# A change to a kernel

A Trainium2 kernel in raw Bass. Each change is traced through the code before it is run; then its result is given, and at the end why.

## The kernel

This version passes the check below. Parts that the changes do not touch are left out, as marked.

~~~python
from contextlib import ExitStack
import concourse.bass as bass
from concourse import mybir
F32 = mybir.dt.float32
I32 = mybir.dt.int32
BF16 = mybir.dt.bfloat16
ALU = mybir.AluOpType
ACT = mybir.ActivationFunctionType
AX = mybir.AxisListType
P = 128
NEG = -9.0e15
EPS = 1e-5
# ... lines 13 to 19 left out
def scope(nc, ctx):
    def sb(name, shape, dt=F32):
        return ctx.enter_context(nc.sbuf_tensor(name, shape, dt))
    def ps(name, shape, dt=F32):
        return ctx.enter_context(nc.psum_tensor(name, shape, dt))
    def sem(name):
        return ctx.enter_context(nc.semaphore(name))
# ... lines 27 to 123 left out
    solve(eng, [dict(w, cand=w["round_cand"])], n_seg, HALVINGS[1], EXTRACTIONS[1])
# ... lines 125 to 136 left out
    eng.match_replace(out=w["work"][:, :], in_to_replace=w["hit8"][:, :], in_values=src, imm_value=BIG_E)
# ... lines 138 to 221 left out
def layer0(nc, d, dims, H, ident):
    N, NP, T = dims
    PAIRS = T // 2
    CH = 512
    SEG = (128, 32)
    SEGS = [-(-NP // g) for g in SEG]
    NC = -(-NP // CH)
# ... lines 229 to 233 left out
    with ExitStack() as ctx:
        sb, ps, sem = scope(nc, ctx)
# ... lines 236 to 239 left out
        adj = [sb(f"adj{i}", [P, NP]) for i in range(2)]
# ... lines 241 to 244 left out
        rowmax, negmax, inv_sum, inv_kept = ([w[n] for w in works] for n in ("rowmax", "negmax", "inv_sum", "inv_kept"))
# ... lines 246 to 250 left out
        gate = sb("gate", [P, 1])
# ... lines 252 to 258 left out
        tr = [ps(f"tr{i}", [P, CH]) for i in range(2)]
# ... lines 260 to 263 left out
        loaded = sem("l0_loaded")
        consts, zeroed = sem("l0_consts"), sem("l0_zeroed")
        adj_loaded = [sem(f"l0_adj_loaded{i}") for i in range(2)]
        adj_free = sem("l0_adj_free")
# ... lines 268 to 274 left out
        tr_ready = sem("l0_tr_ready")
# ... lines 276 to 280 left out
        inv_ready = sem("l0_inv_ready")
# ... lines 282 to 292 left out
        def seq(step, p, slot):
            return (p + step * PAIRS) * 2 + slot
        def over_pairs(eng, pair):
            with eng.Fori(0, (PAIRS - 1) // 2) as pp:
                pair(pp * 2, 0, False)
                pair(pp * 2 + 1, 1, False)
            for p in range((PAIRS - 1) // 2 * 2, PAIRS):
                pair(p, p % 2, p + 1 == PAIRS)
        def chunk(step, p, slot, c):
            return step * STEP_CH + PROJ + (p * 2 + slot) * NC + c
        with nc.Block() as block:
# ... lines 304 to 363 left out
                    def pair(p, b, last):
                        add_self(p, 0)
                        add_self(p, 1)
                        if not last:
                            give_q(p + 1, 0)
                            give_q(p + 1, 1)
                        give_rows(p, 0)
                        give_rows(p, 1)
                        give_attended(p, 0)
                        give_attended(p, 1)
# ... lines 374 to 377 left out
            def _(eng):
# ... lines 379 to 384 left out
                for step in range(2):
                    xf = XR[0] if step == 0 else XR[2]
                    xa = XR[0] if step == 0 else XR[1]
                    def project(which, lhsT, rhs, c):
                        n = step * STEP_CH + which * NC + c
                        eng.wait_ge(lg_free, n + 1)
                        eng.matmul(lg[n % 2][0:DA, 0:rhs.shape[1]], lhsT, rhs, start=True, stop=True)\
                           .then_inc(lg_ready, 1)
                    def logits(p, k):
                        eng.wait_ge(qs_ready, seq(step, p, k) + 1)
                        for c in range(NC):
                            n = chunk(step, p, k, c)
                            bank = chunk(step, 0, k, c) % 2
                            sl = cols(c, N)
                            eng.wait_ge(lg_free, n + 1)
                            eng.matmul(lg[bank][:, 0:sl.stop - sl.start], qs[k][:, :], kT[:, sl],
                                       start=True, stop=True).then_inc(lg_ready, 1)
                        eng.drain()
                        eng.sem_inc(qs_free, 1)
                    def rows(p, k):
                        eng.wait_ge(adj_loaded[k], (p + step * PAIRS + 1) * 16)
                        eng.wait_ge(rawR_ready, seq(step, p, k) + 1)
                        for j in range(T):
                            mm = eng.matmul(accR[:, :], adj[k][:, j * P:(j + 1) * P], xf[:, j, :],
# ... lines 409 to 416 left out
                    def attend(p, b, k):
                        t = seq(step, p, k)
                        eng.wait_ge(w_ready, t + 1)
                        def turn(c):
                            sl = cols(c)
                            for j in range(sl.start // P, sl.stop // P):
                                o = j * P - sl.start
                                mm = eng.transpose(tr[(k * NC + c) % 2][:, o:o + P],
                                                   e[b][k][:, j * P:(j + 1) * P], ident[:, :])
                            mm.then_inc(tr_ready, 1)
                        turn(0)
                        for c in range(NC):
# ... lines 429 to 433 left out
                            sl = cols(c)
                            for j in range(sl.start // P, sl.stop // P):
                                o = j * P - sl.start
                                mm = eng.matmul(accA[:, :], wT[(k * NC + c) % 2][:, o:o + P], xa[:, j, 0:P],
# ... lines 438 to 454 left out
                    def pair(p, b, last):
                        rows(p, 0)
                        rows(p, 1)
                        if not last:
                            logits(p + 1, 0)
                            logits(p + 1, 1)
                        rows_transposed(p, 0)
                        rows_transposed(p, 1)
                        for k in range(2):
                            attend(p, b, k)
                            update(p, k)
# ... lines 466 to 478 left out
            def _(eng):
                eng.sem_inc(lg_free, 2)
                for copied in (rawR_ready, xTR_ready, zs_ready, rowA_ready):
                    eng.sem_inc(copied, 1)
                for step in range(2):
                    def project(which, dst, c):
                        n = step * STEP_CH + which * NC + c
                        eng.wait_ge(lg_ready, n + 1)
                        sl = cols(c)
                        eng.activation(dst[:, sl], lg[n % 2][0:DA, 0:sl.stop - sl.start], ACT.Copy)\
                           .then_inc(lg_free, 1)
                    def copy_logits(p, b, k):
                        for c in range(NC):
                            sl = cols(c, N)
                            eng.wait_ge(lg_ready, chunk(step, p, k, c) + 1)
                            eng.activation(e[b][k][:, sl], lg[chunk(step, 0, k, c) % 2][:, 0:sl.stop - sl.start],
                                           ACT.Copy).then_inc(lg_free, 1)
                    def exps(p, b, k):
                        eng.wait_ge(negmax_ready, seq(step, p, k) + 1)
                        eng.activation(e[b][k][:, 0:N], e[b][k][:, 0:N], ACT.Exp, bias=negmax[k][:, :],
                                       accum_out=works[k]["total"][:, :])
# ... lines 500 to 503 left out
                    def copy_rows(p, k):
                        t = seq(step, p, k)
                        eng.wait_ge(accR_ready, t + 1)
                        eng.activation(rawR[k][:, :], accR[:, :], ACT.Copy).then_inc(rawR_ready, 1)
                    def copy_rows_transposed(p, k):
                        t = seq(step, p, k)
                        eng.wait_ge(xtR_ready, t + 1)
                        eng.activation(xTR[k][:, :], xt[:, 0, :], ACT.Copy).then_inc(xTR_ready, 1)
                    def copy_attended(p, k):
                        t = seq(step, p, k)
                        for c in range(NC):
                            sl = cols(c)
                            n = t * NC + c
                            eng.wait_ge(tr_ready, n + 1)
                            eng.wait_ge(wT_free, n + 1)
                            eng.activation(wT[(k * NC + c) % 2][:, 0:sl.stop - sl.start],
                                           tr[(k * NC + c) % 2][:, 0:sl.stop - sl.start],
                                           ACT.Copy).then_inc(wT_ready, 1)
# ... lines 522 to 525 left out
                        eng.activation(xTA[k][:, :], xt[:, 1, :], ACT.Copy).then_inc(xTA_ready, 1)
                        eng.wait_ge(z_ready, t + 1)
                        eng.activation(zs[k][:, :], zp[:, :], ACT.Copy).then_inc(zs_ready, 1)
                    def pair(p, b, last):
# ... lines 530 to 550 left out
            def _(eng):
                flag = eng.alloc_register("open_flag")
# ... lines 553 to 565 left out
                for step in range(2):
                    def tops(p, b, k):
                        eng.wait_ge(lg_free, 2 + chunk(step, p, k, NC - 1) + 1)
# ... lines 569 to 575 left out
                    def select(p, b, k):
                        top_p_select(eng, works[k], e[b][k][:, :], NP, flag, regs)
                        eng.reciprocal(inv_kept[k][:, :], works[k]["kept"][:, :]).then_inc(w_ready, 1)
                    def pair(p, b, last):
                        eng.wait_ge(e_ready, seq(step, p, 1) + 1)
                        start_search(eng, works, SEGS[step], HALVINGS[step], EXTRACTIONS[step])
                        spread_flags(eng, works)
                        select(p, b, 0)
                        for r in range(2):
                            eng.wait_ge(sum_ready, seq(step, p, r) + 1)
                            eng.reciprocal(inv_sum[r][:, :], rawR[r][:, P:P + 1]).then_inc(inv_ready, 1)
                        if not last:
                            tops(p + 1, 1 - b, 0)
                            tops(p + 1, 1 - b, 1)
                        select(p, b, 1)
# ... lines 591 to 593 left out
def layernorm_rows(eng, x, sq, stat, rstd, std_ready, var_ready, turn, T):
# ... lines 595 to 606 left out
    eng.tensor_scalar(stat[:, :], stat[:, :], 1.0 / P, EPS, ALU.mult, ALU.add).then_inc(var_ready, 1)
    eng.wait_ge(std_ready, turn)
# ... lines 609 to 616 left out
def normalize(nc, d, dims, H):
    N, NP, T = dims
    with ExitStack() as ctx:
        sb, ps, sem = scope(nc, ctx)
        X = sb("ln_x", [P, T, P])
# ... lines 622 to 626 left out
        loaded, var_ready, std_ready = sem("ln_loaded"), sem("ln_var_ready"), sem("ln_std_ready")
        with nc.Block() as block:
            @block.sync
            def _(eng):
                eng.dma_start(X[:, :, :], d["x_rows"]).then_inc(loaded, 16)
                eng.dma_start(g[:, :], d["ln_g"].partition_broadcast(P)).then_inc(loaded, 16)
                eng.dma_start(b[:, :], d["ln_b"].partition_broadcast(P)).then_inc(loaded, 16)
            @block.scalar
            def _(eng):
                roots(eng, stat, std_ready, var_ready, 2)
            @block.vector
            def _(eng):
                def over_tiles(v):
                    return v[:, :].unsqueeze(1).to_broadcast([P, T, P])
                layernorm_rows(eng, H, sq, stat, rstd, std_ready, var_ready, 1, T)
                eng.wait_ge(loaded, 48)
                eng.tensor_tensor(H[:, :, :], H[:, :, :], over_tiles(g), ALU.mult)
                eng.drain()
                eng.tensor_tensor(H[:, :, :], H[:, :, :], over_tiles(b), ALU.add)
                eng.drain()
                eng.tensor_tensor(H[:, :, :], H[:, :, :], X[:, :, :], ALU.add)
                eng.drain()
                layernorm_rows(eng, H, sq, stat, rstd, std_ready, var_ready, 2, T)
def graph_sums(nc, d, dims, H, ident, diag, epm, negs):
    N, NP, T = dims
    HEADS = 3
    BUFS = 4
    with ExitStack() as ctx:
        sb, ps, sem = scope(nc, ctx)
# ... lines 656 to 658 left out
        adj = [sb(f"g_adj{i}", [P, NP]) for i in range(BUFS)]
        pos = [sb(f"pos{i}", [P, NP], BF16) for i in range(2)]
        neg = [sb(f"neg{i}", [P, NP], BF16) for i in range(2)]
        dblock = [sb(f"dblock{i}", [P, P]) for i in range(2)]
        dsum = [sb(f"dsum{i}", [P, 1]) for i in range(2)]
        WT = sb("gat_WT_s", [P, HEADS, P])
        av = sb("gat_a_s", [P, HEADS, 2])
        V = sb("V", [P, 3, HEADS])
# ... lines 667 to 678 left out
        loaded = sem("g_loaded")
        adj_loaded = [sem(f"g_adj_loaded{i}") for i in range(BUFS)]
        adj_free = sem("g_adj_free")
# ... lines 682 to 689 left out
        NC = -(-T // 4)
# ... lines 691 to 696 left out
        with nc.Block() as block:
            @block.sync
            def _(eng):
                eng.dma_start(WT[:, :, :], d["gat_WT"]).then_inc(loaded, 16)
                eng.dma_start(av[:, :, :], d["gat_a"]).then_inc(loaded, 16)
                def load(r, q):
                    t = r * BUFS + q
                    eng.wait_ge(adj_free, t + 1)
                    eng.dma_start(adj[q][:, :], d["adjT"][bass.ds(t * P, P), :]).then_inc(adj_loaded[q], 16)
                over_tiles(eng, load)
                eng.wait_ge(sums_copied, T + 2)
                eng.dma_start(d["nsT"], nsT[:, :]).then_inc(stored, 16)
                eng.wait_ge(stored, 16)
            @block.tensor
            def _(eng):
                eng.sem_inc(adj_free, BUFS)
                eng.sem_inc(mask_free, 2)
                for c in range(NC):
                    if c >= 2:
                        eng.wait_ge(hT_ready, c - 1)
                    for j in range(4 * c, min(4 * c + 4, T)):
                        mm = eng.transpose(tp[c % 2][:, (j % 4) * P:(j % 4 + 1) * P], H[:, j, :], ident[:, :])
                    mm.then_inc(hT_turned, 1)
                eng.wait_ge(loaded, 32)
                for h in range(HEADS):
                    mm = eng.matmul(vp[:, h, :], WT[:, h, :], av[:, h, :], start=True, stop=True)
                mm.then_inc(v_summed, 1)
                eng.wait_ge(hT_ready, NC)
                eng.wait_ge(v_ready, 1)
                for j in range(T):
                    mm = eng.matmul(yp[:, j, :], hT[:, j * P:(j + 1) * P], V[:, :, :].rearrange("p a b -> p (a b)"),
                                    start=True, stop=True)
                mm.then_inc(y_summed, 1)
                eng.wait_ge(y_ready, 1)
                eng.wait_ge(ones_ready, 1)
                def tile(r, q):
# ... lines 733 to 735 left out
                    for j in range(T):
                        mm = eng.matmul(sp[k], H[:, j, :], adj[q][:, j * P:(j + 1) * P],
                                        start=(j == 0), stop=(j == T - 1))
                    mm.then_inc(adj_free, 1)
                    for j in range(T):
                        sl = slice(j * P, (j + 1) * P)
# ... lines 742 to 751 left out
            def _(eng):
                eng.sem_inc(sums_copied, 2)
                for c in range(NC):
                    n = min(512, NP - c * 512)
                    eng.wait_ge(hT_turned, c + 1)
                    eng.activation(hT[:, c * 512:c * 512 + n], tp[c % 2][:, 0:n], ACT.Copy).then_inc(hT_ready, 1)
# ... lines 758 to 767 left out
            def _(eng):
                eng.memset(ones[:, :], 1.0).then_inc(ones_ready, 1)
                eng.wait_ge(v_summed, 1)
                for part in range(3):
                    mm = eng.tensor_copy(V[:, part, :], vp[:, :, part % 2])
                mm.then_inc(v_ready, 1)
# ... lines 774 to 782 left out
                eng.tensor_tensor(y0[:, :, :], y1[:, :, :], Y[:, :, 1, :], ALU.subtract)
                eng.drain()
                eng.tensor_copy(Y[:, :, 2, :], y0[:, :, :]).then_inc(y_ready, 1)
                def masks(r, q):
                    t, k = r * BUFS + q, q % 2
                    eng.wait_ge(adj_loaded[q], (r + 1) * 16)
                    block_ = adj[q][:, bass.ds(t * P, P)]
                    eng.tensor_tensor(dblock[k][:, :], block_, ident[:, :], ALU.mult)
                    eng.drain()
                    eng.tensor_tensor(block_, block_, dblock[k][:, :], ALU.subtract)
                    eng.tensor_reduce(dsum[k][:, :], dblock[k][:, :], AX.X, ALU.add)
                    eng.drain()
                    eng.tensor_copy(diag[:, bass.ds(t, 1)], dsum[k][:, :])
                    eng.wait_ge(mask_free, t + 1)
                    eng.tensor_scalar(pos[k][:, :], adj[q][:, :], 0.0, None, ALU.is_gt)
                    eng.tensor_scalar(neg[k][:, :], adj[q][:, :], 0.0, None, ALU.is_lt)
                    eng.drain()
                    eng.sem_inc(mask_ready, 1)
                over_tiles(eng, masks)
                eng.wait_ge(sums_copied, T + 2)
                eng.tensor_tensor(esum[:, :, :], raw[:, :, 0:6], raw[:, :, 6:12], ALU.add)
                eng.drain()
# ... lines 805 to 822 stand in the diff
        W = sb("gat_W_s", [P, HEADS, P])
        dblock = sb("a_dblock", [P, P])
# ... lines 825 to 850 stand in the diff
        acc_ready = sem("a_acc_ready")
        rows_ready = sem("a_rows_ready")
        rt_ready = sem("a_rt_ready")
# ... lines 854 to 1012 stand in the diff
                regs = [eng.alloc_register(f"neg_group{q}") for q in range(4)]
                eng.memset(w["flags"][:, :], 0.0)
                eng.drain()
# ... lines 1016 to 1071 stand in the diff
        ones = sb("ones_all", [P, P])
        O = sb("O", [P, T, P])
        sq = sb("o_sq", [P, T, P])
        stat = sb("o_stat", [P, T])
        rstd = sb("o_rstd", [P, T])
        h = [sb(f"h_pair{b}", [P, 2, P]) for b in range(2)]
        sT = [[sb(f"sT{g}{b}", [P, 2, P]) for b in range(2)] for g in range(2)]
# ... lines 1079 to 1083 left out
        tp = ps("o_tp", [P, 2, P])
        gp = ps("o_gp", [P, G, 4 * P])
        loaded, ones_ready = sem("o_loaded"), sem("o_ones_ready")
# ... lines 1087 to 1095 left out
        def in_pairs(make, eng):
            with eng.Fori(0, PAIRS // 2) as pp:
                make(pp * 2, 0)
                make(pp * 2 + 1, 1)
            if PAIRS % 2:
                make(PAIRS - 1, (PAIRS - 1) % 2)
        with nc.Block() as block:
            @block.sync
            def _(eng):
                for g, name in enumerate(("edge", "node")):
                    eng.dma_start(Wi[g][:, :], d[f"{name}_WihT"]).then_inc(loaded, 16)
                    eng.dma_start(Wh[g][:, :], d[f"{name}_WhhT"]).then_inc(loaded, 16)
                eng.wait_ge(ones_ready, 1)
                for g, name in enumerate(("edge", "node")):
                    eng.dma_start(bias[g][0:1, 0:3 * P], d[f"{name}_bih"]).then_inc(loaded, 16)
# ... lines 1111 to 1116 stand in the diff
                   .then_inc(stored, 16)
                if N % P:
                    eng.dma_start(d["out"][whole * P:N, :], H[0:N % P, whole, :]).then_inc(stored, 16)
                eng.wait_ge(stored, 32 if N % P else 16)
# ... lines 1121 to 1127 stand in the diff
                    eng.tensor_copy(sT[0][b][:, :, :].rearrange("p a b -> p (a b)"), nsT[:, bass.ds(p * 2 * P, 2 * P)])
                    eng.tensor_copy(sT[1][b][:, :, :].rearrange("p a b -> p (a b)"), gsT[:, bass.ds(p * 2 * P, 2 * P)])
                    eng.drain()
                    eng.sem_inc(tiles_ready, 1)
# ... lines 1132 to 1138 stand in the diff
                    for k in range(2):
                        mm = eng.transpose(tp[:, k, :], h[b][:, k, :], ident[:, :])
                    mm.then_inc(tp_ready, 1)
                    RZ, NN = slice(0, 2 * P), slice(2 * P, 3 * P)
                    eng.wait_ge(hT_ready, p + 1)
                    for k in range(2):
                        eng.wait_ge(gates_used, p * 2 + k + 1)
                        for g in range(2):
                            out = gp[:, k * 2 + g, :]
                            rzp, inp, hnp = out[:, 0:2 * P], out[:, 2 * P:3 * P], out[:, 3 * P:4 * P]
                            eng.matmul(rzp, ones[:, :], bias[g][:, 0:2 * P], start=True, stop=False)
                            eng.matmul(rzp, sT[g][b][:, k, :], Wi[g][:, RZ], start=False, stop=False)
                            eng.matmul(rzp, hTt[:, k, :], Wh[g][:, RZ], start=False, stop=True)
                            eng.matmul(inp, ones[:, :], bias[g][:, 2 * P:3 * P], start=True, stop=False)
                            eng.matmul(inp, sT[g][b][:, k, :], Wi[g][:, NN], start=False, stop=True)
                            eng.matmul(hnp, ones[:, :], bias[g][:, 3 * P:4 * P], start=True, stop=False)
                            mm = eng.matmul(hnp, hTt[:, k, :], Wh[g][:, NN], start=False, stop=True)
                        mm.then_inc(gates_summed, 1)
                in_pairs(sums, eng)
            @block.scalar
            def _(eng):
                def gates(p, b):
                    eng.wait_ge(tp_ready, p + 1)
                    eng.activation(hTt[:, :, :], tp[:, :, :], ACT.Copy).then_inc(hT_ready, 1)
                    eng.wait_ge(mixed, p + 1)
                    for k in range(2):
                        G2 = slice(k * 2, k * 2 + 2)
                        eng.wait_ge(gates_summed, p * 2 + k + 1)
                        eng.activation(rz[:, G2, :], gp[:, G2, 0:2 * P], ACT.Sigmoid).then_inc(rz_ready, 1)
                        eng.wait_ge(arg_ready, p * 2 + k + 1)
                        eng.activation(new[:, G2, :], arg[:, G2, :], ACT.Sigmoid, scale=2.0).then_inc(new_ready, 1)
                in_pairs(gates, eng)
                roots(eng, stat, std_ready, var_ready, 1)
            @block.vector
            def _(eng):
# ... lines 1174 to 1180 left out
                def states(p, b):
# ... lines 1182 to 1200 left out
                    eng.tensor_tensor(O[:, bass.ds(p * 2, 2), :], mix[:, 0:G:2, :], mix[:, 1:G:2, :], ALU.add)
# ... lines 1202 to 1205 left out
                eng.tensor_tensor(O[:, :, :], O[:, :, :], diag[:, :].unsqueeze(2).to_broadcast([P, T, P]), ALU.mult)
                eng.drain()
                eng.tensor_tensor(H[:, :, :], H[:, :, :], O[:, :, :], ALU.add)
                eng.drain()
                layernorm_rows(eng, H, sq, stat, rstd, std_ready, var_ready, 1, T)
                eng.sem_inc(normed, 1)
def program(nc, d, dims):
    N, NP, T = dims
    with ExitStack() as ctx:
        sb, ps, sem = scope(nc, ctx)
        H = sb("H", [P, T, P])
        ident = sb("ident", [P, P])
        layer0(nc, d, dims, H, ident)
        normalize(nc, d, dims, H)
        diag = sb("diag", [P, T])
# ... lines 1221 to 1229 stand in the diff
    import numpy as np
    import concourse.bacc as bacc
    from concourse.bass_utils import run_bass_kernel_spmd
    c = np.ascontiguousarray
    N, D = x.shape
    T = -(-N // P)
    T += T % 2
    NP = T * P
    rows = np.concatenate([x] + [x[-1:]] * (NP - N), axis=0)
    adj_rows = np.zeros((NP, NP), adj.dtype)
    adj_rows[:N, :N] = adj
    arrays = {
        "x_rows": rows,
        "x_t": c(rows.T),
        "adj": adj_rows,
        "adjT": c(adj_rows.reshape(T, P, T, P).transpose(0, 3, 2, 1)).reshape(NP, NP),
# ... lines 1246 to 1251 left out
        "edge_bih": L1_gnn_edge_bih.reshape(1, -1), "edge_bhh": L1_gnn_edge_bhh.reshape(1, -1),
        "node_WihT": c(L1_gnn_node_Wih.T), "node_WhhT": c(L1_gnn_node_Whh.T),
        "node_bih": L1_gnn_node_bih.reshape(1, -1), "node_bhh": L1_gnn_node_bhh.reshape(1, -1),
    }
    arrays = {f"in_{name}": c(a) for name, a in arrays.items()}
    nc = bacc.Bacc("TRN2", target_bir_lowering=False, num_devices=1)
# ... lines 1258 to 1263 stand in the diff
    return r.results[0]["out_rows"]
~~~

## The check

Each version is built for the chip and then run in the instruction-level simulator with its race detector on. The run must end, and the outputs must be finite and agree with the reference within bounds. A version can fail by a data race, a semaphore race, a deadlock, NaN or inf, wrong values, a read of memory that it has not written, or a refusal by the build. The simulator fills memory that was never written with NaN and refuses most reads of bytes that still belong to an earlier tile.

## Change 1, to the kernel above

~~~diff
--- before.py
+++ after.py
@@ -805,18 +805,21 @@
                 eng.tensor_tensor(esum[:, :, :], esum[:, :, :], raw[:, :, 12:18], ALU.add)
                 eng.drain()
                 eng.scalar_tensor_tensor(epm[:, :, :], esum[:, :, :], 0.2, esum[:, :, :], ALU.mult, ALU.max)
-def attention(nc, d, dims, H, ident, epm, negs, gsT):
+def attention(nc, d, dims, H, ident, epm, negs):
     N, NP, T = dims
     HEADS = 3
     PAIRS = T // 2
     NC = -(-NP // 512)
-    HALF = NP // 2
+    PER_PAIR = 2 * HEADS * NC
+    BANKS = 6
     RING = 3
+    LEAD = BANKS - 1
+    order = [(k, h) for k in range(2) for h in range(HEADS)]
     with ExitStack() as ctx:
         sb, ps, sem = scope(nc, ctx)
         EB = sb("EB", [P, 2 * HEADS, NP])
         adj = [sb(f"a_adj{i}", [P, NP]) for i in range(2)]
-        off = sb("off", [P, NP])
+        adjT = sb("a_adjT", [P, NP])
         negmask = sb("negmask", [P, NP], mybir.dt.uint8)
         prob = [sb(f"prob{i}", [P, NP]) for i in range(HEADS)]
         pT = [sb(f"pT{i}", [P, 512]) for i in range(RING)]
@@ -825,26 +828,25 @@
         mx = [sb(f"a_mx{i}", [P, 1]) for i in range(HEADS)]
         gate = sb("a_gate", [P, 1])
         negmax = [sb(f"a_negmax{i}", [P, 1]) for i in range(HEADS)]
-        den = [sb(f"a_den{i}", [P, 2]) for i in range(HEADS)]
+        den = [sb(f"a_den{i}", [P, 1]) for i in range(HEADS)]
         inv = [sb(f"a_inv{i}", [P, 1]) for i in range(HEADS)]
         rows = sb("a_rows", [P, P])
         rowsT = sb("a_rowsT", [P, HEADS, P])
+        gs = [sb(f"a_gs{i}", [P, P]) for i in range(2)]
         w = {"flags": sb("a_flags", [P, 32]), "flags_t": sb("a_flags_t", [P, 32]),
              "flag_max": sb("a_flag_max", [P, 1]), "flag_int": sb("a_flag_int", [P, 1], I32)}
-        tr = [ps(f"a_tr{i}", [P, 512]) for i in range(RING)]
-        acc = ps("a_acc", [P, P])
-        rt = ps("a_rt", [P, P])
-        sup = ps("a_sup", [P, P])
+        tr = [ps(f"a_tr{i}", [P, 512]) for i in range(BANKS)]
+        acc = ps("a_acc", [P, 2, P])
+        rs = ps("a_rs", [P, 2, P])
+        rt, sup = rs[:, 0, :], rs[:, 1, :]
         loaded = sem("a_loaded")
         adj_loaded = [sem(f"a_adj_loaded{i}") for i in range(2)]
-        adj_free = sem("a_adj_free")
-        prob_free = sem("a_prob_free")
-        eb_turned, eb_ready = sem("a_eb_turned"), sem("a_eb_ready")
-        diag_out = sem("a_diag_out")
+        adjT_loaded = [sem(f"a_adjT_loaded{c}") for c in range(NC)]
+        eb_turned = sem("a_eb_turned")
+        eb_copied = [sem(f"a_eb_copied{i}") for i in range(2)]
         logit_ready = sem("a_logit_ready")
         exp_ready = sem("a_exp_ready")
         inv_ready = sem("a_inv_ready")
-        weight_ready = sem("a_weight_ready")
         tr_ready = sem("a_tr_ready")
         pT_ready = sem("a_pT_ready")
         pT_free = sem("a_pT_free")
@@ -854,159 +856,165 @@
         rowsT_ready = sem("a_rowsT_ready")
         sup_ready = sem("a_sup_ready")
         sup_copied = sem("a_sup_copied")
-        def seq(p, k, h):
-            return (p * 2 + k) * HEADS + h
-        def ring(k, h, c):
-            return ((k * HEADS + h) * NC + c) % RING
+        gs_stored = sem("a_gs_stored")
+        EB_GROUPS = 2 * HEADS * NC
+        def width(c):
+            return min(512, NP - c * 512)
+        def blocks(c):
+            return range(4 * c, min(4 * c + 4, T))
+        def seq(p, n):
+            return p * 2 * HEADS + n
+        def chunk(p, g):
+            return p * PER_PAIR + g
+        def over_pairs(eng, pair):
+            pair(0, True, False)
+            with eng.Fori(1, PAIRS - 1) as p:
+                pair(p, False, False)
+            pair(PAIRS - 1, False, True)
         with nc.Block() as block:
             @block.sync
             def _(eng):
+                eng.dma_start(adj[0][:, :], d["adj"][0:P, :]).then_inc(adj_loaded[0], 16)
                 eng.dma_start(W[:, :, :], d["gat_W"]).then_inc(loaded, 16)
+                eng.dma_start(adj[1][:, :], d["adj"][P:2 * P, :]).then_inc(adj_loaded[1], 16)
+                for c in range(NC):
+                    sl = slice(c * 512, c * 512 + width(c))
+                    eng.dma_start(adjT[:, sl], d["adjT"][0:P, sl]).then_inc(adjT_loaded[c], 16)
+                def after(p, k, more_rows, more_turned):
+                    if more_rows:
+                        eng.wait_ge(logit_ready, seq(p, k * HEADS + HEADS - 1) + 1)
+                        eng.dma_start(adj[k][:, :], d["adj"][bass.ds((p * 2 + k + 2) * P, P), :])\
+                           .then_inc(adj_loaded[k], 16)
+                    if more_turned:
+                        for c in range(NC):
+                            sl = slice(c * 512, c * 512 + width(c))
+                            eng.wait_ge(pT_ready, chunk(p, (k * HEADS + HEADS - 1) * NC + c) + 1)
+                            eng.dma_start(adjT[:, sl], d["adjT"][bass.ds((p * 2 + k + 1) * P, P), sl])\
+                               .then_inc(adjT_loaded[c], 16)
+                with eng.Fori(0, PAIRS - 1) as p:
+                    after(p, 0, True, True)
+                    after(p, 1, True, True)
+                after(PAIRS - 1, 0, False, True)
+            @block.gpsimd
+            def _(eng):
                 with eng.Fori(0, PAIRS) as p:
                     for k in range(2):
-                        eng.wait_ge(adj_free, p * 2 + k + 1)
-                        eng.dma_start(adj[k][:, :], d["adj"][bass.ds((p * 2 + k) * P, P), :])\
-                           .then_inc(adj_loaded[k], 16)
+                        t = p * 2 + k
+                        eng.wait_ge(sup_copied, t + 1)
+                        eng.dma_start(d["gsT"][:, bass.ds(t * P, P)], gs[k][:, :]).then_inc(gs_stored, 16)
+                eng.wait_ge(gs_stored, 16 * T)
             @block.tensor
             def _(eng):
-                eng.sem_inc(prob_free, 3)
-                eng.sem_inc(pT_free, RING)
-                eng.sem_inc(sup_ready, 1)
-                for g in range(2 * HEADS * NC):
+                for g in range(EB_GROUPS):
                     h, c = g // NC, g % NC
                     if g >= 2:
-                        eng.wait_ge(eb_ready, g - 1)
-                    for j in range(4 * c, min(4 * c + 4, T)):
+                        eng.wait_ge(eb_copied[g % 2], g // 2)
+                    for j in blocks(c):
                         mm = eng.transpose(tr[g % 2][:, (j % 4) * P:(j % 4 + 1) * P],
                                            epm[:, j, h:h + 1].to_broadcast([P, P]), ident[:, :])
                     mm.then_inc(eb_turned, 1)
-                eng.wait_ge(eb_ready, 2 * HEADS * NC)
+                for i in range(2):
+                    eng.wait_ge(eb_copied[i], EB_GROUPS // 2)
                 eng.wait_ge(loaded, 16)
-                def finish(p, k, h):
-                    q = seq(p, k, h)
-                    eng.wait_ge(rows_ready, q + 2)
-                    eng.wait_ge(rowsT_ready, q + 1)
-                    eng.transpose(rt[:, :], rows[:, :], ident[:, :]).then_inc(rt_ready, 1)
+                def turn(p, g, first, last_read):
+                    if g >= PER_PAIR:
+                        p, g = p + 1, g - PER_PAIR
+                    n, c = g // NC, g % NC
+                    if c == 0:
+                        eng.wait_ge(exp_ready, seq(p, n) + 1)
+                    if not (first and g < BANKS):
+                        eng.wait_ge(pT_ready, chunk(p, g) - BANKS + 1)
+                    for j in blocks(c):
+                        mm = eng.transpose(tr[g % BANKS][:, (j % 4) * P:(j % 4 + 1) * P],
+                                           prob[order[n][1]][:, j * P:(j + 1) * P], ident[:, :])
+                        if last_read and j == 4 * c and len(blocks(c)) > 1:
+                            mm.then_inc(pT_free, 1)
+                    mm.then_inc(tr_ready, 1)
+                def turn_rows(p, n):
+                    q = seq(p, n)
+                    eng.wait_ge(rows_ready, q + 1)
+                    eng.wait_ge(rowsT_ready, q)
+                    eng.transpose(rt, rows[:, :], ident[:, :]).then_inc(rt_ready, 1)
+                def project(p, n):
+                    k, h = order[n]
                     if h == HEADS - 1:
-                        eng.wait_ge(rowsT_ready, q + 2)
-                        eng.wait_ge(sup_copied, p * 2 + k + 1)
+                        t = p * 2 + k
+                        eng.wait_ge(rowsT_ready, seq(p, n) + 1)
+                        eng.wait_ge(sup_copied, t)
                         for g in range(HEADS):
-                            mm = eng.matmul(sup[:, :], W[:, g, :], rowsT[:, g, :],
+                            mm = eng.matmul(sup, W[:, g, :], rowsT[:, g, :],
                                             start=(g == 0), stop=(g == HEADS - 1))
                         mm.then_inc(sup_ready, 1)
-                def head(p, k, h, before):
-                    q = seq(p, k, h)
-                    eng.wait_ge(weight_ready, q + 1)
-                    def turn(c):
-                        for j in range(4 * c, min(4 * c + 4, T)):
-                            mm = eng.transpose(tr[ring(k, h, c)][:, (j % 4) * P:(j % 4 + 1) * P],
-                                               prob[h][:, j * P:(j + 1) * P], ident[:, :])
-                        mm.then_inc(tr_ready, 1)
-                    for c in range(RING - 1):
-                        turn(c)
-                    for c in range(NC):
-                        if c + RING - 1 < NC:
-                            turn(c + RING - 1)
-                        if c == 3 and before is not None:
-                            finish(*before)
-                        eng.wait_ge(pT_ready, q * NC + c + 1)
-                        if c == 0:
-                            eng.wait_ge(rows_ready, q + 1)
-                        for j in range(4 * c, min(4 * c + 4, T)):
-                            mm = eng.matmul(acc[:, :], pT[ring(k, h, c)][:, (j % 4) * P:(j % 4 + 1) * P],
+                def pair(p, first, last):
+                    for g in range(PER_PAIR):
+                        n, c = g // NC, g % NC
+                        if g + LEAD < PER_PAIR or not last:
+                            turn(p, g + LEAD, first and g + LEAD < PER_PAIR, c == 0 and not (first and g == 0))
+                        before = None if first and n == 0 else (p, n - 1) if n else (p - 1, len(order) - 1)
+                        if before is not None and c == 3:
+                            turn_rows(*before)
+                        if before is not None and c == NC - 1:
+                            project(*before)
+                        eng.wait_ge(pT_ready, chunk(p, g) + 1)
+                        if c == 0 and not (first and n < 2):
+                            eng.wait_ge(rows_ready, seq(p, n) - 1)
+                        for j in blocks(c):
+                            mm = eng.matmul(acc[:, n % 2, :], pT[g % RING][:, (j % 4) * P:(j % 4 + 1) * P],
                                             H[:, j, :], start=(j == 0), stop=(j == T - 1))
-                            if c + RING == NC and j == 4 * c:
-                                mm.then_inc(prob_free, 1)
-                        if c == NC - 1:
-                            mm.then_inc(acc_ready, 1)
-                            eng.drain()
-                            eng.sem_inc(pT_free, 1)
-                        else:
-                            mm.then_inc(pT_free, 1)
-                def pair(p, before):
-                    for k in range(2):
-                        for h in range(HEADS):
-                            head(p, k, h, before)
-                            before = (p, k, h)
-                pair(0, None)
-                with eng.Fori(1, PAIRS) as p:
-                    pair(p, (p - 1, 1, HEADS - 1))
-                finish(PAIRS - 1, 1, HEADS - 1)
+                        mm.then_inc(acc_ready if c == NC - 1 else pT_free, 1)
+                for g in range(LEAD):
+                    turn(0, g, True, False)
+                over_pairs(eng, pair)
+                turn_rows(PAIRS - 1, len(order) - 1)
+                project(PAIRS - 1, len(order) - 1)
             @block.scalar
             def _(eng):
-                for copied in (rows_ready, rowsT_ready, sup_copied):
-                    eng.sem_inc(copied, 1)
-                for g in range(2 * HEADS * NC):
+                for g in range(0, EB_GROUPS, 2):
                     h, c = g // NC, g % NC
-                    n = min(512, NP - c * 512)
                     eng.wait_ge(eb_turned, g + 1)
-                    eng.activation(EB[:, h, c * 512:c * 512 + n], tr[g % 2][:, 0:n], ACT.Copy)\
-                       .then_inc(eb_ready, 1)
-                def exp(p, k, h, part):
-                    sl = slice(0, HALF) if part == 0 else slice(HALF, NP)
-                    if part == 0:
-                        eng.wait_ge(logit_ready, seq(p, k, h) + 1)
-                    eng.activation(prob[h][:, sl], prob[h][:, sl], ACT.Exp, bias=negmax[h][:, :],
-                                   accum_out=den[h][:, part:part + 1])
-                    if part == 1:
-                        eng.drain()
-                        eng.sem_inc(exp_ready, 1)
-                def finish(p, k, h):
-                    q = seq(p, k, h)
+                    eng.activation(EB[:, h, c * 512:c * 512 + width(c)], tr[g % 2][:, 0:width(c)], ACT.Copy)\
+                       .then_inc(eb_copied[0], 1)
+                def exp(p, n):
+                    if n >= len(order):
+                        p, n = p + 1, n - len(order)
+                    h = order[n][1]
+                    eng.wait_ge(logit_ready, seq(p, n) + 1)
+                    eng.activation(prob[h][:, :], prob[h][:, :], ACT.Exp, bias=negmax[h][:, :],
+                                   accum_out=den[h][:, :])
+                    eng.drain()
+                    eng.sem_inc(exp_ready, 1)
+                def copy_rows(p, n):
+                    eng.wait_ge(acc_ready, seq(p, n) + 1)
+                    eng.wait_ge(inv_ready, seq(p, n) + 1)
+                    eng.activation(rows[:, :], acc[:, n % 2, :], ACT.Copy, scale=inv[order[n][1]][:, :])\
+                       .then_inc(rows_ready, 1)
+                def copy_turned(p, n):
+                    k, h = order[n]
                     t = p * 2 + k
-                    eng.wait_ge(rt_ready, q + 1)
+                    eng.wait_ge(rt_ready, seq(p, n) + 1)
                     if h == 0:
+                        eng.wait_ge(sup_ready, t)
+                    eng.activation(rowsT[:, h, :], rt, ACT.Copy).then_inc(rowsT_ready, 1)
+                    if h == HEADS - 1:
                         eng.wait_ge(sup_ready, t + 1)
-                    eng.activation(rowsT[:, h, :], rt[:, :], ACT.Copy).then_inc(rowsT_ready, 1)
-                    if h == HEADS - 1:
-                        eng.wait_ge(sup_ready, t + 2)
-                        eng.activation(gsT[:, bass.ds(t * P, P)], sup[:, :], ACT.Copy, scale=1.0 / HEADS)
+                        eng.wait_ge(gs_stored, 16 * t - 16 * k)
+                        eng.activation(gs[k][:, :], sup, ACT.Copy, scale=1.0 / HEADS)
                         eng.drain()
                         eng.sem_inc(sup_copied, 1)
-                def copies(p, k, h, before, ahead):
-                    q = seq(p, k, h)
-                    for c in range(NC):
-                        n = min(512, NP - c * 512)
-                        eng.wait_ge(tr_ready, q * NC + c + 1)
-                        eng.wait_ge(pT_free, q * NC + c + 1)
-                        eng.activation(pT[ring(k, h, c)][:, 0:n], tr[ring(k, h, c)][:, 0:n], ACT.Copy)\
-                           .then_inc(pT_ready, 1)
-                        if c == 4 and before is not None:
-                            finish(*before)
-                        if c in (1, 3) and ahead is not None:
-                            exp(*ahead, c // 2)
-                    eng.wait_ge(acc_ready, q + 1)
-                    eng.wait_ge(inv_ready, q + 1)
-                    eng.activation(rows[:, :], acc[:, :], ACT.Copy, scale=inv[h][:, :]).then_inc(rows_ready, 1)
-                order = [(k, h) for k in range(2) for h in range(HEADS)]
-                AHEAD = 2
-                def pair(p, before, last):
-                    for n, (k, h) in enumerate(order):
-                        if n + AHEAD < len(order):
-                            ahead = (p, *order[n + AHEAD])
-                        else:
-                            ahead = None if last else (p + 1, *order[n + AHEAD - len(order)])
-                        copies(p, k, h, before, ahead)
-                        before = (p, k, h)
-                for n in range(AHEAD):
-                    exp(0, *order[n], 0)
-                    exp(0, *order[n], 1)
-                pair(0, None, False)
-                with eng.Fori(1, PAIRS - 1) as p:
-                    pair(p, (p - 1, 1, HEADS - 1), False)
-                pair(PAIRS - 1, (PAIRS - 2, 1, HEADS - 1), True)
-                finish(PAIRS - 1, 1, HEADS - 1)
-            @block.gpsimd
-            def _(eng):
-                eng.sem_inc(adj_free, 2)
-                with eng.Fori(0, PAIRS) as p:
-                    for k in range(2):
-                        for h in range(HEADS):
-                            eng.wait_ge(exp_ready, seq(p, k, h) + 1)
-                            eng.tensor_tensor(prob[h][:, :], prob[h][:, :], adj[k][:, :], ALU.mult)
-                            eng.drain()
-                            eng.sem_inc(weight_ready, 1)
-                        eng.sem_inc(adj_free, 1)
+                def pair(p, first, last):
+                    for n in range(len(order)):
+                        before = None if first and n == 0 else (p, n - 1) if n else (p - 1, len(order) - 1)
+                        if before is not None:
+                            copy_rows(*before)
+                        if n + 2 < len(order) or not last:
+                            exp(p, n + 2)
+                        if before is not None:
+                            copy_turned(*before)
+                exp(0, 0)
+                exp(0, 1)
+                over_pairs(eng, pair)
+                copy_rows(PAIRS - 1, len(order) - 1)
+                copy_turned(PAIRS - 1, len(order) - 1)
             @block.vector
             def _(eng):
                 flag = eng.alloc_register("negative_flag")
@@ -1016,56 +1024,80 @@
                 eng.tensor_reduce(w["flags"][:, 0:1], negs[:, :], AX.X, ALU.max)
                 spread_flags(eng, [w])
                 load_flag(eng, w, flag, regs)
-                eng.wait_ge(eb_ready, 2 * HEADS * NC)
-                def without_diagonal(p, k):
+                for g in range(1, EB_GROUPS, 2):
+                    h, c = g // NC, g % NC
+                    eng.wait_ge(eb_turned, g + 1)
+                    eng.tensor_copy(EB[:, h, c * 512:c * 512 + width(c)], tr[g % 2][:, 0:width(c)])\
+                       .then_inc(eb_copied[1], 1)
+                eng.drain()
+                eng.wait_ge(eb_copied[0], EB_GROUPS // 2)
+                def masks(p, k):
                     eng.wait_ge(adj_loaded[k], (p + 1) * 16)
+                    eng.memset(gate[:, :], 0.0)
                     block_ = adj[k][:, bass.ds((p * 2 + k) * P, P)]
-                    eng.tensor_tensor(dblock[:, :], block_, ident[:, :], ALU.mult)
-                    eng.drain()
-                    eng.tensor_tensor(block_, block_, dblock[:, :], ALU.subtract)
-                    eng.drain()
-                    eng.tensor_scalar(off[:, :], adj[k][:, :], 0.0, NEG, ALU.is_le, ALU.mult)
-                    eng.drain()
-                def logits(p, k, h):
-                    eng.wait_ge(prob_free, seq(p, k, h) + 1)
+                    with eng.If(eng.snap(flag) > 0):
+                        eng.tensor_tensor(dblock[:, :], block_, ident[:, :], ALU.mult)
+                        eng.drain()
+                        eng.tensor_tensor(block_, block_, dblock[:, :], ALU.subtract)
+                        eng.drain()
+                        eng.tensor_scalar(negmask[:, :], adj[k][:, :], 0.0, None, ALU.is_lt)
+                        eng.drain()
+                    eng.tensor_scalar(adj[k][:, :], adj[k][:, :], 0.0, NEG, ALU.is_le, ALU.mult)
+                    eng.drain()
+                    eng.scalar_tensor_tensor(block_, ident[:, :], NEG, block_, ALU.mult, ALU.min)
+                    eng.drain()
+                def logits(p, n, early):
+                    if n >= len(order):
+                        p, n = p + 1, n - len(order)
+                    k, h = order[n]
+                    if h == 0:
+                        masks(p, k)
+                    if not early:
+                        eng.wait_ge(tr_ready, (seq(p, n) - 2) * NC)
                     eng.memset(gate[:, :], 0.0)
-                    eng.tensor_tensor_reduce(prob[h][:, :], off[:, :], EB[:, h, :], 1.0, -3.0e38,
+                    eng.tensor_tensor_reduce(prob[h][:, :], adj[k][:, :], EB[:, h, :], 1.0, -3.0e38,
                                              ALU.add, ALU.max, mx[h][:, :])
                     eng.drain()
                     with eng.If(eng.snap(flag) > 0):
-                        eng.tensor_scalar(negmask[:, :], adj[k][:, :], 0.0, None, ALU.is_lt)
-                        eng.drain()
                         eng.copy_predicated(prob[h][:, :], negmask[:, :], EB[:, HEADS + h, :])
                         eng.drain()
                         eng.tensor_reduce(mx[h][:, :], prob[h][:, :], AX.X, ALU.max)
                         eng.drain()
                     eng.tensor_scalar(negmax[h][:, :], mx[h][:, :], -1.0, None, ALU.mult)\
                        .then_inc(logit_ready, 1)
-                def inverse(p, k, h):
-                    eng.wait_ge(exp_ready, seq(p, k, h) + 1)
-                    eng.tensor_reduce(inv[h][:, :], den[h][:, :], AX.X, ALU.add)
-                    eng.drain()
-                    eng.reciprocal(inv[h][:, :], inv[h][:, :]).then_inc(inv_ready, 1)
-                def pair(p, before):
-                    for k in range(2):
-                        for h in range(HEADS):
-                            if h == 0:
-                                without_diagonal(p, k)
-                            logits(p, k, h)
-                            if before is not None:
-                                inverse(*before)
-                            before = (p, k, h)
-                pair(0, None)
-                with eng.Fori(1, PAIRS) as p:
-                    pair(p, (p - 1, 1, HEADS - 1))
-                inverse(PAIRS - 1, 1, HEADS - 1)
-def gates_and_output(nc, d, dims, H, ident, diag, gsT):
+                def weigh(p, n, first):
+                    k, h = order[n]
+                    for c in range(NC):
+                        g = n * NC + c
+                        eng.wait_ge(tr_ready, chunk(p, g) + 1)
+                        if h == 0:
+                            eng.wait_ge(adjT_loaded[c], (p * 2 + k + 1) * 16)
+                        if not (first and g < RING):
+                            eng.wait_ge(pT_free, chunk(p, g) - RING + 1)
+                        eng.tensor_tensor(pT[g % RING][:, 0:width(c)], tr[g % BANKS][:, 0:width(c)],
+                                          adjT[:, c * 512:c * 512 + width(c)], ALU.mult).then_inc(pT_ready, 1)
+                def inverse(p, n):
+                    eng.wait_ge(exp_ready, seq(p, n) + 1)
+                    if not (isinstance(p, int) and p == 0 and n < HEADS):
+                        eng.wait_ge(rows_ready, seq(p, n) - HEADS + 1)
+                    eng.reciprocal(inv[order[n][1]][:, :], den[order[n][1]][:, :]).then_inc(inv_ready, 1)
+                def pair(p, first, last):
+                    for n in range(len(order)):
+                        if n + 2 < len(order) or not last:
+                            logits(p, n + 2, first and n == 0)
+                        inverse(p, n)
+                        weigh(p, n, first)
+                logits(0, 0, True)
+                logits(0, 1, True)
+                over_pairs(eng, pair)
+def gates_and_output(nc, d, dims, H, ident, diag):
     N, NP, T = dims
     PAIRS = T // 2
     G = 4
     with ExitStack() as ctx:
         sb, ps, sem = scope(nc, ctx)
         nsT = sb("o_nsT", [P, NP])
+        gsT = sb("o_gsT", [P, NP])
         Wi = [sb(f"Wi{g}", [P, 3 * P]) for g in range(2)]
         Wh = [sb(f"Wh{g}", [P, 3 * P]) for g in range(2)]
         bias = [sb(f"bias{g}", [P, 4 * P]) for g in range(2)]
@@ -1111,6 +1143,7 @@
                     eng.dma_start(bias[g][1:2, 0:2 * P], d[f"{name}_bhh"][:, 0:2 * P]).then_inc(loaded, 16)
                     eng.dma_start(bias[g][1:2, 3 * P:4 * P], d[f"{name}_bhh"][:, 2 * P:3 * P]).then_inc(loaded, 16)
                 eng.dma_start(nsT[:, :], d["nsT"]).then_inc(loaded, 16)
+                eng.dma_start(gsT[:, :], d["gsT"]).then_inc(loaded, 16)
                 eng.wait_ge(normed, 1)
                 whole = N // P
                 eng.dma_start(d["out"][0:whole * P, :].rearrange("(t p) d -> p t d", p=P), H[:, 0:whole, :])\
@@ -1121,7 +1154,7 @@
             @block.gpsimd
             def _(eng):
                 eng.sem_inc(tiles_free, 2)
-                eng.wait_ge(loaded, 16 * 11)
+                eng.wait_ge(loaded, 16 * 12)
                 def give(p, b):
                     eng.wait_ge(tiles_free, p + 1)
                     eng.tensor_copy(h[b][:, :, :], H[:, bass.ds(p * 2, 2), :])
@@ -1132,7 +1165,7 @@
                 in_pairs(give, eng)
             @block.tensor
             def _(eng):
-                eng.wait_ge(loaded, 16 * 11)
+                eng.wait_ge(loaded, 16 * 12)
                 eng.wait_ge(ones_ready, 1)
                 def sums(p, b):
                     eng.wait_ge(tiles_ready, p + 1)
@@ -1221,9 +1254,8 @@
         epm = sb("epm", [P, T, 6])
         negs = sb("negs", [P, T])
         graph_sums(nc, d, dims, H, ident, diag, epm, negs)
-        gsT = sb("gsT", [P, NP])
-        attention(nc, d, dims, H, ident, epm, negs, gsT)
-        gates_and_output(nc, d, dims, H, ident, diag, gsT)
+        attention(nc, d, dims, H, ident, epm, negs)
+        gates_and_output(nc, d, dims, H, ident, diag)
 def kernel(x, adj, L0_gnn_W1, L0_gnn_W2, L0_gnn_W3, L0_gnn_U1, L0_gnn_U2, L0_gnn_ln_g, L0_gnn_ln_b,
            L1_gnn_gat_W, L1_gnn_gat_a, L1_gnn_edge_Wih, L1_gnn_edge_Whh, L1_gnn_edge_bih, L1_gnn_edge_bhh,
            L1_gnn_node_Wih, L1_gnn_node_Whh, L1_gnn_node_bih, L1_gnn_node_bhh):
@@ -1258,6 +1290,7 @@
     d = {name[3:]: nc.dram_tensor(name, a.shape, F32, kind="ExternalInput").ap() for name, a in arrays.items()}
     d["x_rows"] = d["x_rows"].rearrange("(t p) d -> p t d", p=P)
     d["nsT"] = nc.dram_tensor("nsT_scratch", (P, NP), F32, kind="Internal").ap()
+    d["gsT"] = nc.dram_tensor("gsT_scratch", (P, NP), F32, kind="Internal").ap()
     d["out"] = nc.dram_tensor("out_rows", (N, D), F32, kind="ExternalOutput").ap()
     program(nc, d, (N, NP, T))
     r = run_bass_kernel_spmd(nc, [arrays], core_ids=[0])
~~~

### Trace

1. Hunks in order.
   - Signature: `gsT` leaves; `BANKS = 6`, `RING = 3`, `LEAD = 5`.
   - Buffers: `off` becomes `adjT`; `den` is [P,1]; `gs` pair is added. PSUM becomes six `tr`, one `acc` [P,2,P], and one `rs` split into `rt` and `sup`.
   - Semaphores: `adjT_loaded[c]`, `eb_copied[2]` and `gs_stored` arrive; `adj_free`, `prob_free`, `eb_ready`, `diag_out` and `weight_ready` leave.
   - Sync: row and transposed loads. GpSimd: stores `gs` to DRAM `gsT`.
   - Tensor: turns five chunks ahead; `acc` half is `n % 2`.
   - Scalar: whole-row exp; `copy_rows` and `copy_turned`.
   - Vector: in-place mask, weighting from PSUM into `pT`.
   - Gates: loads `o_gsT`, waits for 12 DMAs. Program: DRAM scratch.

2. Is `adjT` laid out like the turned probabilities? The host builds `adjT[t*P+b, j*P+a] = adj[t*P+a, j*P+b]`. Transposing a `prob` block gives partition b, column a. The product in `weigh` matches. VectorE reads one PSUM operand and one SBUF operand, which is legal.

3. Does the in-place mask keep its meaning? `is_le, mult NEG` gives NEG or 0; then `min(ident*NEG, block_)` makes the diagonal NEG. `negmask` is formed before the overwrite, from a block without its diagonal. The diagonal remains in `adjT`, but its exponential is 0 whenever the row has another candidate. A row with none would gain about adj_ii/NP; the input data are left out, so no failure follows.

4. Can the loads overwrite live data? `adj[k]` reloads after `logit_ready` reaches `seq(p, 3k+2)+1`, the last logits of that tile. `adjT` slice c reloads after `pT_ready` passes head 3k+2, chunk c. Tile t waits for 16(t+1), one DMA per semaphore in flight. The last load is tile T-1 from `after(PAIRS-1, 0, False, True)`. Closed.

5. Does `pT_free` count correctly? Chunks with c < NC-1 increment on their matmul. The last chunk of a head is released by the first transpose of the following `turn`, at c == 0. T is even, so every block group has at least two tiles and `len(blocks(c)) > 1` holds. TensorE matmuls complete in program order, so that transpose follows the last read. For n=5 in the last pair, the turn exists when 5·NC+5 < 6·NC, so NC must be at least 6. With NC=6, g=30 turns chunk 35; with NC=5 the release would be missing. N is left out, so this place cannot decide the verdict.

6. Do the engines block each other? Take NC=6. At g=6, TensorE turns chunk 11 after `pT_ready >= 6`; VectorE's chunk 5 needs `pT_free >= 3`, already supplied. Chunk 6 needs `pT_free >= 4`, also supplied. Head n+1's first turn waits for exp n+1, issued on ScalarE after `copy_rows(n-2)`. `turn_rows(n-1)` at c=3 waits for `copy_rows(n-1)`, whose `inv_ready` comes from VectorE before it weighs head n-1. No cycle appears.

7. Are small buffers protected? `prob[h]` is rewritten at head n after `tr_ready >= (n-2)*NC`, thus after head n-3 was turned. `inv[h]` waits for `rows_ready >= seq-2`. `rows` is rewritten after `copy_turned` waited for `rt_ready`. `rowsT[:,0]` waits for `sup_ready >= t`. `gs[k]` waits for 32p; at k=0 exactly 2p stores have been issued, so all must have landed. At k=1 that count was already met. GpSimd waits for `16*T` before the later load.

8. Setup of EB: `tr[g % 2]` is reused after its own reader reached g//2. TensorE waits for both readers before chunk transposes. VectorE drains and waits for ScalarE's half. `o_gsT` is filled before the raised wait of 16·12.

9. PSUM amounts: six `tr` tensors of 2 KiB take six banks, leaving two for `acc` (2·128·4 = 1024 bytes) and `rs` (1024 bytes). `acc` spans 128 partitions, and its two halves lie in one bank if it does not straddle a bank boundary.

10. Is `rs` kept apart between engines? `project` waits for the `rowsT_ready` that follows the read of `rt`. `turn_rows(n)` waits for `rows_ready >= q+1`, and that copy follows the drained `sup` copy on ScalarE. Both halves are separated by waits.

11. Is `acc` kept apart likewise? TensorE uses `wait_ge(rows_ready, seq(p, n) - 1)` before head n, or no wait for n < 2 of the first pair. At p=0, n=1, `acc_ready` becomes 1 with head 0 finished. ScalarE may then execute `activation(rows, acc[:, 0, :])`. TensorE meanwhile has no `rows_ready` wait and starts `matmul(acc[:, 1, :], ...)` once `pT_ready >= NC+1`.

12. Does another wait close that? The first wait for head 0's copied rows is `turn_rows` at c == 3, after matmuls of chunks 0, 1 and 2. `pT_ready` comes from VectorE, whose weighting of head 1 does not wait for that copy. A middle case, p=1 n=3, has seq 9: the wait is for 8 copied heads, heads 0 to 7, while head 8's copy stays unordered with head 9's writes. The same holds in the last pair.

13. The bytes are disjoint, but the Trainium skill's PSUM page says a TensorE write and a ScalarE read on the same bank and quadrant at once collide even at disjoint columns. The earlier version waited `rows_ready >= q+1` before the first matmul of a head, which kept the two apart; the new count drops that separation.

14. Weighing: step 11 is a same-bank overlap unordered in every pair of consecutive heads, ahead of the data-dependent diagonal in step 3 and the size-dependent release in step 5. The forecast is a PSUM bank conflict on `acc`. The remaining doubt is whether the detector judges by bank or only by bytes; by bytes alone the traced waits would let the kernel through.

Verdict before the run: it fails with a data race (chance of passing: 45 in 100).

### Result

The version failed with a data race.

~~~text
PsumBankConflict: PSUM bank conflict (core 0): PE WRITE(a_acc) and the earlier Activation READ(a_acc) both use PSUM bank 6, partitions 0-31, and nothing orders them: the earlier instruction is Activation instruction #1246 and engine PE is only synchronized with Activation instructions through #1244.
Prior Instruction I-19020 : ACT Activation wait:S[a_inv_ready]>=1 out=[dt.float32@a_rows_set:[[128, 128], [1, 128]]] in=[dt.float32@a_acc_set:[[256, 128], [1, 128]], 0, dt.float32@a_inv0_set:[[1, 128], [1, 1]], 0] func=ActivationFunctionType.Copy  update:S[a_rows_ready]++1
Current Instruction I-17612 :  PE Matmult wait:S[a_pT_ready]>=8 out=[dt.float32@a_acc_set+128:[[256, 128], [1, 128]]] in=[dt.float32@H_set:[[3328, 128], [1, 128]], dt.float32@pT1_set:[[512, 128], [1, 128]]] start_tensor_calc=True stop_tensor_calc=False tile_size=(128, 128) tile_position=(0, 0) 
~~~

## Trying a fix

Steps 11 to 13 found it: PE WRITE(a_acc) at `a_acc_set+128`, waiting only for `a_pT_ready` >= 8, is unordered with Activation #1246 reading `a_acc` in bank 6; PE is synchronized through #1244. Each head's first matmul must wait for the preceding head's copy.

~~~diff
--- before.py
+++ after.py
@@ -957,6 +957,6 @@
                             project(*before)
                         eng.wait_ge(pT_ready, chunk(p, g) + 1)
-                        if c == 0 and not (first and n < 2):
-                            eng.wait_ge(rows_ready, seq(p, n) - 1)
+                        if c == 0 and not (first and n == 0):
+                            eng.wait_ge(rows_ready, seq(p, n))
                         for j in blocks(c):
                             mm = eng.matmul(acc[:, n % 2, :], pT[g % RING][:, (j % 4) * P:(j % 4 + 1) * P],
~~~

Waiting for `seq(p, n)` copies puts every earlier read of `acc` before the head's first matmul; `acc_ready` already orders the other direction. The new risk is a deadlock, but `copy_rows` of head n-1 needs only its finished sums, its inverse, and `copy_turned` of head n-2, whose transpose and projection TensorE issued during head n-1. PSUM stays at eight banks and six-bank rotation survives. A hidden fault elsewhere remains the main doubt. Chance of passing: 86 in 100.

The patched version passed the check.

The pass confirms that the patch cures the bank conflict without a deadlock in the simulator; it was not run on a chip. It gives up the overlap of one head's copy with the next head's first matmuls into `acc`, so the second half of `acc` no longer serves a purpose. The forecast's list of what `copy_rows` of head n-1 needs omits the exponential of head n+1, which ScalarE runs just before `copy_turned` of head n-2 and which waits for `logit_ready`. VectorE makes those logits before the inverse and the weighting of head n-1, so that wait closes no cycle. The check reported no other fault.

## Why change 1 failed

The rule comes from the simulator's message and the Trainium skill's PSUM page: two engines may not use one bank and quadrant at once, even at disjoint columns. Before the change, ScalarE's one initial credit and `rows_ready >= q + 1` let a head start only after q real copies. By that page an overlap on a chip raises `PSUM_COLLISION` and the colliding read mostly returns wrong data.

The trace in hindsight. Steps 11 to 13 decided it and hold. The result settles the doubt of step 14: the detector judges by bank, not by bytes alone. The printed row step of 3328 for H settles the size left open in step 5: T=26 and NC=7, so at n=5, c=0 the turn of chunk 40 lies below 42 and the release is issued. The diagonal question in step 3 rested on left-out input data; the patched version has the same mask and passed, which shows only that the check's inputs do not expose it.

To carry over. When a change double-buffers a PSUM accumulator and relaxes its reuse wait, check whether both halves share a bank and a 32-partition quadrant. If they do, the writing engine must still wait for the previous half's reader on another engine.
